# A change to a kernel

A Trainium2 kernel in raw Bass. Each change is traced through the code before it is run; then its result is given, and at the end why.

## The inputs

From the reference program:

~~~python
kernel_name = 'mk_flamingo_gated_d1_seqx_r4_c88f54'
~~~

The reference program's inputs, by name, type and shape:

~~~text
x: float32 [32, 112, 256]
ctx_1024: float32 [32, 375, 256]
g_xattn: float32 [1]
g_ffn: float32 [1]
L0_xattn_Wq: float32 [256, 256]
L0_xattn_bq: float32 [256]
L0_xattn_Wk: float32 [256, 256]
L0_xattn_bk: float32 [256]
L0_xattn_Wv: float32 [256, 256]
L0_xattn_bv: float32 [256]
L0_xattn_Wo: float32 [256, 256]
L0_xattn_bo: float32 [256]
L0_xattn_w1: float32 [64, 3]
L0_xattn_b1: float32 [64]
L0_xattn_w2: float32 [64, 64]
L0_xattn_b2: float32 [64]
L0_xattn_w3: float32 [1, 64]
L0_xattn_b3: float32 [1]
L0_ffn_w_gate: float32 [1024, 256]
L0_ffn_w_up: float32 [1024, 256]
L0_ffn_w_down: float32 [256, 1024]
~~~

## The kernel

This version passes the check below. Parts that the changes do not touch are left out, as marked.

~~~python
import math
from contextlib import ExitStack
import concourse.bass as bass
from concourse import mybir
F32 = mybir.dt.float32
BF16 = mybir.dt.bfloat16
ALU = mybir.AluOpType
ACT = mybir.ActivationFunctionType
AX = mybir.AxisListType
B, SQ, SK, D = 32, 112, 375, 256
H, DK = 16, 16
P = 128
C = D // P
HG = P // DK
KC = 3
KR = SK // KC
VW = 32
F = 1024
FC = F // P
DH = 64
LOG_T_MIN, LOG_T_MAX = math.log(0.1), math.log(10.0)
EPS = 1e-5
ROUND = 1.5 * 2.0 ** 23
FLT_MAX = 3.4028234663852886e38
PARTS = 3
K_STACK = [0, 1, 2, 0, 1, 0]
STACK = len(K_STACK) * DK
MROW = STACK
SLOTS = 8
RING = 4
BACK = 20
LOOP_FROM = 6
TURNS = (B - 2 - LOOP_FROM) // RING
def attention(nc, cst, x_d, ctx_d, qbounce, res, st2):
    es = ExitStack()
    with es:
        def sb(name, shape, dt=F32):
            return es.enter_context(nc.sbuf_tensor(name, shape, dt))
        def ps(name, shape, dt=F32):
            return es.enter_context(nc.psum_tensor(name, shape, dt))
        def sem(name):
            return es.enter_context(nc.semaphore(name))
# ... lines 43 to 49 left out
        ident, identb = sb("ident_sb", [P, P]), sb("identb_sb", [P, P], BF16)
        hmask = sb("hmask_sb", [P, HG])
        tgbo = sb("tgbo", [P, D])
        st1, mv = sb("st1", [SQ, B, 6]), sb("mv", [SQ, B, 2])
        rstd, vpe, sdev = sb("rstd", [SQ, B]), sb("vpe", [SQ, B]), sb("sdev", [SQ, B])
        ctxt = sb("ctxt", [P, RING, C, SK])
        xn, xnt = sb("xn", [SQ, D]), sb("xnt", [P, C, SQ])
# ... lines 57 to 63 left out
        nmp, nmr, nmt = sb("nmp", [SQ, PARTS, H], BF16), sb("nmr", [SQ, H]), sb("nmt", [PARTS * H, SQ], BF16)
# ... lines 65 to 73 left out
        rl, on, onn, ong = sb("rl", [SQ, H]), sb("on", [SQ, D]), sb("onn", [SQ, D]), sb("ong", [SQ, D])
# ... lines 75 to 77 left out
        RIDE, RIDE_M = KC * SQ, (KC + 1) * SQ
        p_o = ps("p_o", [P, H // 4, SQ])
        p_m = ps("p_m", [P, 512])
        s_gate = sem("s_gate")
        s_w, s_x, s_k = sem("s_weights"), sem("s_x_loaded"), sem("s_consts")
        s_ctx = [sem(f"s_ctx{i}") for i in range(RING)]
        s_pre = sem("s_setup_dve")
        s_prp, s_pra = sem("s_setup_pool"), sem("s_setup_act")
        s_xn, s_xt, s_xtc = sem("s_xn"), sem("s_xt"), sem("s_xt_copied")
# ... lines 87 to 95 left out
        s_h1, s_g1, s_h2, s_g2, s_h3, s_lt, s_ltx, s_c = (sem(f"s_mlp_{i}") for i in ("h1", "g1", "h2", "g2", "h3", "logt", "clip", "c"))
# ... lines 97 to 99 left out
        WEIGHTS = 15
        TGBO = 3
        def count(per_batch, n_s, j, extra=0):
            return per_batch * n_s + extra + (RING * per_batch) * j
        def ring_count(per_use, n_s, j, ring=RING):
            return per_use * (n_s // ring + 1) + (RING // ring * per_use) * j
        def pair_count(n_s, j):
            return n_s // 2 + 2 * j
        def held(engine, value):
            return value if isinstance(value, int) else engine.snap(value)
        ORDER = [(0, "K0"), (1, "K1"), (2, "OP"), (3, "H2"), (3, "Q"), (4, "V0"), (5, "V1"), (6, "OB")]
        RIDERS = {0: ["OT"], 1: ["XT", "MT"], 2: ["H1"], 3: ["H3"]}
        def active(piece, n):
            if piece in ("V0", "V1"):
                return 0 <= n < B
            if piece in ("XT", "K0", "K1", "Q"):
                return 0 <= n + 1 < B
            if piece == "MT":
                return 0 <= n - 1 < B
            if piece in ("H1", "H2", "H3"):
                return n % 2 == 0 and 2 <= n <= B
            if piece in ("OT", "OP"):
                return 0 <= n - 4 < B
            return 0 <= n - 3 < B
# ... lines 124 to 135 left out
        def before(piece, n, j):
            names = [q for _, q in ORDER]
            at = names.index(piece)
            while n >= -1:
                at -= 1
                if at < 0:
                    n, at = n - 1, len(names) - 1
                if n >= -1 and active(names[at], n):
                    return emptied(names[at], n, j)
            return None
        def timeline(engine, slot):
            for t in range(-SLOTS, SLOTS * LOOP_FROM):
                slot(t, 0)
            with engine.Fori(0, TURNS) as j:
                for u in range(SLOTS * RING):
                    slot(SLOTS * LOOP_FROM + u, j)
            for t in range(SLOTS * (LOOP_FROM + RING * TURNS), SLOTS * (B + 4)):
                slot(t, 0)
        block = es.enter_context(nc.Block())
        @block.sync
        def _(sp):
            sp.dma_start(res[:, :, :], x_d.rearrange("b s d -> s b d")).then_inc(s_x, 16)
            for i in range(2):
                sp.dma_start(ctxt[:, i], ctx_d[i].rearrange("(c p) k -> p c k", p=P)).then_inc(s_ctx[i], 16)
            for dst, name in ((wq, "wqt"), (wk, "wkt"), (wv, "wvt"), (wo, "wot")):
                sp.dma_start(dst[:, :, :], cst[name].rearrange("(c p) o -> p c o", p=P)).then_inc(s_w, 16)
            for dst, name in ((bq, "bq"), (bk, "bk"), (bv, "bv"), (bo, "bo"), (w2t, "w2t"), (w3b, "w3b"),
                              (b1, "b1"), (b2, "b2"), (b3, "b3"), (gx, "gx")):
                sp.dma_start(dst[:, :], cst[name]).then_inc(s_w, 16)
            sp.dma_start(w1b[:, :, :], cst["w1b"]).then_inc(s_w, 16)
            sp.dma_start(ident[:, :], cst["ident"]).then_inc(s_k, 16)
            sp.dma_start(hmask[:, :], cst["hmask"]).then_inc(s_k, 16)
            def slot(t, j):
                n, p = divmod(t, SLOTS)
                f = n + 1
                if p == 0 and n >= 0 and n + 2 < B:
                    src = ctx_d[held(sp, n + 2 + RING * j)]
                    if n >= 2:
                        sp.wait_ge(s_vmm, count(2, n - 2, j, 2))
                    sp.dma_start(ctxt[:, (n + 2) % RING], src.rearrange("(c p) k -> p c k", p=P)).then_inc(s_ctx[(n + 2) % RING], 16)
                if p == 1 and 0 <= n - 1 < B:
                    b = n - 1
                    sp.wait_ge(s_mtc, count(1, b, j, 1))
                    sp.dma_start(qst[b % RING][MROW:MROW + PARTS], nmt[:, :]).then_inc(s_mrow, 16)
                if p == 4 and f < B:
                    if f >= RING:
                        sp.wait_ge(s_st, count(2 * SLOTS, f - RING, j, 2 * SLOTS))
                        sp.sem_inc(s_gate, 1)
                    sp.wait_ge(s_kp2, count(2, f, j, 2))
                    for i, part in enumerate(K_STACK):
                        for c in range(C):
                            dst = kst[f % RING][i * DK:(i + 1) * DK].rearrange("d (h c) k -> d h c k", c=C)[:, :, c, :]
                            sp.dma_start(dst, kp[:, f % 2, c, part, :]).then_inc(s_kst[f % RING], 16)
                    sp.wait_ge(s_qp2, count(1, f, j, 1))
                    sp.dma_start(qbounce[f % RING].rearrange("r (p c) q -> p r (c q)", c=C),
                                 qp[:, f % 2].rearrange("p r c q -> p r (c q)")).then_inc(s_qd, 16)
                    sp.wait_ge(s_qd, count(16, f, j, 16))
                    for row, first in ((0, 0), (3, 1), (5, 2)):
                        src = qbounce[f % RING][first:PARTS].rearrange("r (d h) q -> (r d) (h q)", d=DK)
                        dst = qst[f % RING][row * DK:(row + PARTS - first) * DK].rearrange("p h q -> p (h q)")
                        sp.dma_start(dst, src).then_inc(s_qst[f % RING], 16)
            timeline(sp, slot)
        @block.gpsimd
        def _(pool):
            for i in range(RING):
                nc.gpsimd.memset(va[i][:, :, :, DK:VW], 1.0).then_inc(s_prp, 1)
                pool.wait_ge(s_prp, 2 * i + 1)
                nc.gpsimd.memset(kst[i][MROW:MROW + PARTS, :, :], 1.0).then_inc(s_prp, 1)
                pool.wait_ge(s_prp, 2 * i + 2)
            def slot(t, j):
                n, p = divmod(t, SLOTS)
                f, m = n + 1, n - 3
                if p == 0 and 0 <= n - 1 < B:
                    b = n - 1
                    src = nm[:, b % RING, :]
                    pool.wait_ge(s_max, count(SLOTS, b, j, SLOTS))
                    if b > 0:
                        pool.wait_ge(s_mt, count(1, b, j))
                    pool.sem_inc(s_gate, 1)
                    nc.gpsimd.tensor_scalar(nmp[:, 0], src, 1.0, 0.0, ALU.mult, ALU.add).then_inc(s_mpx, 1)
                    pool.wait_ge(s_mpx, count(3, b, j, 1))
                    nc.gpsimd.tensor_tensor(nmr[:, :], src, nmp[:, 0], ALU.subtract).then_inc(s_mpx, 1)
                    pool.wait_ge(s_mpx, count(3, b, j, 2))
                    pool.sem_inc(s_gate, 1)
                    nc.gpsimd.tensor_scalar(nmp[:, 1], nmr[:, :], 1.0, 0.0, ALU.mult, ALU.add).then_inc(s_mpx, 1)
                    pool.wait_ge(s_mpx, count(3, b, j, 3))
                    nc.gpsimd.tensor_tensor(nmp[:, 2], nmr[:, :], nmp[:, 1], ALU.subtract).then_inc(s_mp, 1)
                if p in (0, 1) and f < B:
                    c = p
                    pool.wait_ge(s_kr1, count(2, f, j, c + 1))
                    pool.sem_inc(s_gate, 1)
                    nc.gpsimd.tensor_scalar(kp[:, f % 2, c, 1], r1k[:, c], 1.0, 0.0, ALU.mult, ALU.add).then_inc(s_kp1, 1)
                    pool.wait_ge(s_kp1, count(2, f, j, c + 1))
                    nc.gpsimd.tensor_tensor(kp[:, f % 2, c, 2], r1k[:, c], kp[:, f % 2, c, 1], ALU.subtract).then_inc(s_kp2, 1)
                if p == 3 and f < B:
                    pool.wait_ge(s_qr1, count(2, f, j, 2))
                    pool.sem_inc(s_gate, 1)
                    nc.gpsimd.tensor_scalar(qp[:, f % 2, 1], r1q[:, :, :], 1.0, 0.0, ALU.mult, ALU.add).then_inc(s_qp1, 1)
                    pool.wait_ge(s_qp1, count(1, f, j, 1))
                    nc.gpsimd.tensor_tensor(qp[:, f % 2, 0], r1q[:, :, :], qp[:, f % 2, 1], ALU.subtract).then_inc(s_qp2, 1)
                if p == 6 and 0 <= m < B:
                    if m == 0:
                        pool.wait_ge(s_x, 16)
                        pool.wait_ge(s_pre, TGBO)
                    if m > 0:
                        pool.wait_ge(s_x2, count(1, m, j))
                    nc.gpsimd.tensor_tensor(xb[:, :], res[:, m + RING * j, :], tgbo[0:SQ, :], ALU.add).then_inc(s_xb, 1)
                    pool.wait_ge(s_on, count(1, m, j, 1))
                    pool.sem_inc(s_gate, 1)
                    nc.gpsimd.tensor_scalar(onn[:, :], on[:, :], 0.0, -FLT_MAX, ALU.min, ALU.max).then_inc(s_onx, 1)
                    nc.gpsimd.tensor_scalar(on[:, :], on[:, :], FLT_MAX, 0.0, ALU.min, ALU.max).then_inc(s_onx, 1)
                    if m > 0:
                        pool.wait_ge(s_ott, count(1, m, j))
                    pool.wait_ge(s_onx, count(2, m, j, 2))
                    nc.gpsimd.tensor_tensor(ong[:, :], onn[:, :], on[:, :], ALU.add).then_inc(s_ong, 1)
            timeline(pool, slot)
# ... lines 252 to 254 left out
            def chain(ins):
                steps[0] += 1
                ins.then_inc(s_pre, 1)
                dve.wait_ge(s_pre, steps[0])
# ... lines 259 to 315 left out
                    def upto(i):
                        dve.wait_ge(s_fx, 7 * (n // 2 - 1) + i + (7 * 2) * j)
# ... lines 318 to 375 left out
        def _(act):
# ... lines 377 to 380 left out
            def slot(t, j):
# ... lines 382 to 397 left out
                if p == 2 and f < B:
# ... lines 399 to 401 left out
                    for c in range(C):
                        last = nc.scalar.copy(xnt[:, c, :], p_t[c][:, RIDE:RIDE + SQ])
                    last.then_inc(s_xtc, 1)
                if p == 3 and pair:
                    act.wait_ge(s_h2, pair_count(n, j))
                    if n > 2:
                        act.wait_ge(s_h3, pair_count(n, j) - 1)
                    nc.scalar.activation(hid2[:, :], p_m[0:DH, 0:2 * H], ACT.Gelu, bias=b2[:, 0:1]).then_inc(s_g2, 1)
                if 0 <= t - 1 < SLOTS * B:
                    ne, pe_ = divmod(t - 1, SLOTS)
# ... lines 412 to 420 left out
                if 0 <= r < SLOTS * B:
# ... lines 422 to 424 left out
                    for i in range(2):
                        h = 2 * pr + i
                        act.wait_ge(s_st, count(2 * SLOTS, nr, j, h + 1))
                        if h == 0 and nr % 2 == 0:
                            act.wait_ge(s_c, nr // 2 + 1 + 2 * j)
                        nc.scalar.activation(pt[:, (2 * r + i) % 8], p_t[i][0:KR, 0:RIDE].rearrange("k (c q) -> k c q", c=KC), ACT.Exp,
                                             scale=ct[0:KR, nr % RING, h:h + 1]).then_inc(s_e2, 1)
                if p == 2 and pair:
                    act.wait_ge(s_h1, pair_count(n, j))
                    if n > 2:
                        act.wait_ge(s_h2, pair_count(n, j) - 1)
                    nc.scalar.activation(hid1[:, :], p_t[0][0:DH, RIDE:RIDE + 2 * H], ACT.Gelu, bias=b1[:, 0:1]).then_inc(s_g1, 1)
                if p == 3 and pair:
                    act.wait_ge(s_h3, pair_count(n, j))
                    nc.scalar.activation(lt[:, :], p_t[0][:, RIDE:RIDE + 2 * H], ACT.Identity, bias=b3[:, 0:1]).then_inc(s_lt, 1)
                if p == 4 and pair:
                    act.wait_ge(s_ltx, 3 * (n // 2) + 6 * j)
                    r0 = (n - 2) % RING
                    nc.scalar.activation(ct[:, r0:r0 + 2].rearrange("p b h -> p (b h)"), lt2[:, :], ACT.Exp, scale=-1.0).then_inc(s_c, 1)
                if p in (0, 1) and f < B:
                    c = p
# ... lines 446 to 457 left out
                if p == 5 and 0 <= m < B:
                    act.wait_ge(s_pv, count(4, m, j, 4))
                    if m > 0:
                        act.wait_ge(s_ob, count(1, m, j))
                    nc.scalar.copy(oa[:, :, :], p_o[:, :, :]).then_inc(s_oc, 1)
            timeline(act, slot)
        @block.tensor
        def _(pe):
            pe.wait_ge(s_pre, 11)
            def take(piece, n, j):
                free = before(piece, n, j)
                if free is not None:
                    pe.wait_ge(*free)
            def slot(t, j):
                n, p = divmod(t, SLOTS)
                f, m, m4 = n + 1, n - 3, n - 4
                mm = nc.tensor.matmul
                if p == 3 and active("H2", n):
                    take("H2", n, j)
                    pe.wait_ge(s_g1, pair_count(n, j))
                    pe.sem_inc(s_gate, 1)
                    mm(p_m[0:DH, 0:2 * H], w2t[:, :], hid1[:, :], start=True, stop=True).then_inc(s_h2, 1)
                if 0 <= t < SLOTS * B:
                    if p == 0:
# ... lines 482 to 503 left out
                if p == 3 and f < B:
                    take("Q", n, j)
                    pe.wait_ge(s_xtc, count(1, f, j, 1))
                    for c in range(C):
                        for k in range(C):
# ... lines 509 to 527 left out
                if 0 <= r < SLOTS * B:
                    nr, pr = divmod(r, SLOTS)
                    if pr == 0:
                        pe.wait_ge(s_mrow, count(16, nr, j, 16))
                        if nr == 0:
                            pe.wait_ge(s_prp, 2 * RING)
                    for i in range(2):
                        h = 2 * pr + i
# ... lines 536 to 547 left out
                if p == 1 and active("XT", n):
                    pe.wait_ge(s_xn, count(1, f, j, 1))
                    for c in range(C):
                        last = nc.tensor.transpose(p_t[c][:, RIDE:RIDE + SQ], xn[:, c * P:(c + 1) * P], ident[0:SQ, 0:SQ])
                    last.then_inc(s_xt, 1)
                if p == 1 and active("MT", n):
                    pe.wait_ge(s_mp, count(1, n - 1, j, 1))
                    pe.sem_inc(s_gate, 1)
                    nc.tensor.transpose(p_t[0].ap().bitcast(BF16)[0:PARTS * H, 2 * RIDE_M:2 * RIDE_M + SQ], nmp[:, :, :].rearrange("q r h -> q (r h)"),
                                        identb[0:SQ, 0:SQ]).then_inc(s_mt, 1)
                if p == 2 and active("H1", n):
                    pe.wait_ge(s_feat, pair_count(n, j))
# ... lines 560 to 562 left out
                    mm(hp, w1b[0:SQ, 1], nm[:, r0:r0 + 2].rearrange("q b h -> q (b h)"), start=False, stop=False)
                    mm(hp, w1b[0:SQ, 2], fd[:, :], start=False, stop=True).then_inc(s_h1, 1)
                if p == 3 and active("H3", n):
                    pe.wait_ge(s_g2, pair_count(n, j))
                    mm(p_t[0][:, RIDE:RIDE + 2 * H], w3b[:, :], hid2[:, :], start=True, stop=True).then_inc(s_h3, 1)
                g = r - 2
                if 0 <= g < SLOTS * B and g % 2 == 1:
# ... lines 570 to 582 left out
def ffn(nc, cst, res, st2, out_d):
    es = ExitStack()
    with es:
        def sb(name, shape, dt=F32):
            return es.enter_context(nc.sbuf_tensor(name, shape, dt))
        def ps(name, shape, dt=F32):
            return es.enter_context(nc.psum_tensor(name, shape, dt))
        def sem(name):
            return es.enter_context(nc.semaphore(name))
        WC = D * F // P
        wraw = [sb(f"wraw{i}", [P, WC]) for i in range(3)]
        wq8 = [sb(f"wq8_{i}", [P, WC], BF16) for i in range(3)]
        wsum, wtot = sb("wsum", [P, 3]), sb("wtot", [P, 3])
        wscale = sb("wscale", [P, 3])
        ones, identb, ident = sb("ones", [P, P]), sb("identb2", [P, P], BF16), sb("ident2", [P, P])
        gf, tgf, tgd = sb("gf_sb", [P, 1]), sb("tgf", [P, 1]), sb("tgd", [P, 1])
        mv, rstd, vpe, sdev = sb("mv2", [SQ, B, 2]), sb("rstd2", [SQ, B]), sb("vpe2", [SQ, B]), sb("sdev2", [SQ, B])
        xn = [sb(f"fxn{i}", [SQ, D]) for i in range(2)]
        xr = [sb(f"fxr{i}", [SQ, D]) for i in range(2)]
        xq = [sb(f"fxq{i}", [SQ, D], BF16) for i in range(2)]
        xqt = [sb(f"fxqt{i}", [P, C, SQ], BF16) for i in range(2)]
        sc = [sb(f"fsc{i}", [SQ, 12]) for i in range(2)]
        sg = [sb(f"fsg{i}", [SQ, F]) for i in range(2)]
        hh = [sb(f"fh{i}", [SQ, F]) for i in range(2)]
        hr = [sb(f"fhr{i}", [SQ, F]) for i in range(2)]
        hq = [sb(f"fhq{i}", [SQ, F], BF16) for i in range(2)]
        hqt = [sb(f"fhqt{i}", [P, FC, SQ], BF16) for i in range(2)]
        yo = [sb(f"fyo{i}", [SQ, D]) for i in range(2)]
        p_g, p_u = ps("p_g", [P, F]), ps("p_u", [P, F])
        p_xt = ps("p_xt", [P, C, SQ], BF16)
        p_ht = ps("p_ht", [P, FC, SQ], BF16)
        p_y = [ps(f"p_y{i}", [P, 512]) for i in range(2)]
        s_w, s_pre, s_pra, s_prp, s_tot = (sem(f"s_f_{i}") for i in ("weights", "setup_dve", "setup_act", "setup_pool", "wtotals"))
        s_xn, s_sx, s_xr, s_xc, s_xq, s_xt, s_xtc = (sem(f"s_f_{i}") for i in ("xn", "xscale", "xround", "xclip", "xquant", "xt", "xt_copied"))
        s_gu, s_sg, s_h, s_sh, s_hr, s_hc, s_hq = (sem(f"s_f_{i}") for i in ("gateup", "silu", "h", "hscale", "hround", "hclip", "hquant"))
        s_ht, s_htc, s_y, s_yo = (sem(f"s_f_{i}") for i in ("ht", "ht_copied", "down", "y"))
        s_out = [sem("s_f_out0"), sem("s_f_out1")]
        s_gate = sem("s_f_gate")
        block = es.enter_context(nc.Block())
        @block.sync
        def _(sp):
            sp.dma_start(wraw[0][:, :], cst["wgt"].rearrange("(c p) o -> p c o", p=P)).then_inc(s_w, 16)
            sp.dma_start(wraw[1][:, :], cst["wut"].rearrange("(c p) o -> p c o", p=P)).then_inc(s_w, 16)
            sp.dma_start(wraw[2][:, :], cst["wdt"].rearrange("(c p) o -> p c o", p=P)).then_inc(s_w, 16)
            sp.dma_start(ident[:, :], cst["ident"]).then_inc(s_w, 16)
            sp.dma_start(gf[:, :], cst["gf"]).then_inc(s_w, 16)
            with sp.Fori(0, B // 2) as j:
                for i in range(2):
                    sp.wait_ge(s_yo, 2 * j + (i + 1))
                    sp.dma_start(out_d[2 * j + i], yo[i][:, :]).then_inc(s_out[i], 16)
            for i in range(2):
                sp.wait_ge(s_out[i], 16 * (B // 2))
        @block.gpsimd
        def _(pool):
            nc.gpsimd.memset(ones[:, :], 1.0).then_inc(s_prp, 1)
            pool.wait_ge(s_pre, 4)
            for i in range(3):
                nc.gpsimd.tensor_scalar(wraw[i][:, :], wraw[i][:, :], wscale[:, i:i + 1], ROUND, ALU.mult, ALU.add).then_inc(s_prp, 1)
            for i in range(3):
                pool.wait_ge(s_prp, 2 + i)
                nc.gpsimd.tensor_scalar(wraw[i][:, :], wraw[i][:, :], -ROUND, 1.0, ALU.add, ALU.mult).then_inc(s_prp, 1)
            for i in range(3):
                pool.wait_ge(s_prp, 5 + i)
                nc.gpsimd.tensor_scalar(wq8[i][:, :], wraw[i][:, :], 1.0, -1.0, ALU.min, ALU.max).then_inc(s_prp, 1)
            with pool.Fori(0, B // 2) as j:
                for i in range(2):
                    n = 2 * j + i
                    pool.wait_ge(s_xr, n + 1)
                    pool.sem_inc(s_gate, 1)
                    nc.gpsimd.tensor_scalar(xr[i][:, :], xr[i][:, :], ROUND + 127.0, ROUND - 128.0, ALU.min, ALU.max).then_inc(s_xc, 1)
                    pool.wait_ge(s_hr, n + 1)
                    pool.sem_inc(s_gate, 1)
                    nc.gpsimd.tensor_scalar(hr[i][:, :], hr[i][:, :], ROUND + 127.0, ROUND - 128.0, ALU.min, ALU.max).then_inc(s_hc, 1)
        @block.vector
        def _(dve):
            steps = [0]
            def chain(ins):
                steps[0] += 1
                ins.then_inc(s_pre, 1)
                dve.wait_ge(s_pre, steps[0])
            dve.wait_ge(s_w, 80)
            for i in range(3):
                last = nc.vector.tensor_reduce(wsum[:, i:i + 1], wraw[i][:, :], axis=AX.X, op=ALU.add, apply_absolute_value=True)
            chain(last)
            nc.vector.tensor_copy(identb[:, :], ident[:, :])
            dve.wait_ge(s_tot, 1)
            chain(nc.vector.tensor_scalar(wtot[:, :], p_y[0][:, 0:3], 1.0 / (D * F), None, ALU.mult))
            chain(nc.vector.tensor_scalar(wtot[:, :], wtot[:, :], 1e-5, None, ALU.max))
            chain(nc.vector.reciprocal(wscale[:, :], wtot[:, :]))
            dve.wait_ge(s_pra, 1)
            chain(nc.vector.tensor_tensor(tgd[:, :], tgf[:, :], wtot[:, 2:3], ALU.mult))
            for b in range(B):
                last = nc.vector.bn_aggr(mv[:, b], st2[:, b])
            chain(last)
            chain(nc.vector.tensor_scalar(vpe[:, :], mv[:, :, 1], EPS, None, ALU.add))
            dve.wait_ge(s_pra, 2)
            chain(nc.vector.reciprocal(rstd[:, :], sdev[:, :]))
            with dve.Fori(0, B // 2) as j:
                for i in range(2):
                    n = 2 * j + i
                    s = sc[i]
                    nc.vector.tensor_scalar(xn[i][:, :], res[:, n, :], mv[:, n, 0:1], rstd[:, bass.ds(n, 1)], ALU.subtract, ALU.mult).then_inc(s_xn, 1)
                    dve.wait_ge(s_xn, 4 * n + 1)
                    nc.vector.tensor_reduce(s[:, 0:1], xn[i][:, :], axis=AX.X, op=ALU.max, apply_absolute_value=True).then_inc(s_xn, 1)
                    dve.wait_ge(s_xn, 4 * n + 2)
                    nc.vector.tensor_scalar(s[:, 1:2], s[:, 0:1], 1e-5, 1.0 / 127.0, ALU.max, ALU.mult).then_inc(s_xn, 1)
                    dve.wait_ge(s_xn, 4 * n + 3)
                    nc.vector.reciprocal(s[:, 2:3], s[:, 1:2]).then_inc(s_xn, 1)
                    nc.vector.tensor_scalar(s[:, 4:6], wtot[0:SQ, 0:2], s[:, 1:2], None, ALU.mult).then_inc(s_sx, 1)
                    dve.wait_ge(s_xc, n + 1)
                    nc.vector.tensor_scalar(xq[i][:, :], xr[i][:, :], -ROUND, None, ALU.add).then_inc(s_xq, 1)
                    dve.wait_ge(s_xt, n + 1)
                    nc.vector.tensor_copy(xqt[i][:, :, :], p_xt[:, :, :]).then_inc(s_xtc, 1)
                    dve.wait_ge(s_sg, n + 1)
                    nc.vector.scalar_tensor_tensor(out=hh[i][:, :], in0=p_u[0:SQ, :], scalar=s[:, 5:6], in1=sg[i][:, :],
                                                   op0=ALU.mult, op1=ALU.mult).then_inc(s_h, 1)
                    dve.wait_ge(s_h, 3 * n + 1)
                    nc.vector.tensor_reduce(s[:, 6:7], hh[i][:, :], axis=AX.X, op=ALU.max, apply_absolute_value=True).then_inc(s_h, 1)
                    dve.wait_ge(s_h, 3 * n + 2)
                    nc.vector.tensor_scalar(s[:, 7:8], s[:, 6:7], 1e-5, 1.0 / 127.0, ALU.max, ALU.mult).then_inc(s_h, 1)
                    dve.wait_ge(s_h, 3 * n + 3)
                    nc.vector.reciprocal(s[:, 8:9], s[:, 7:8]).then_inc(s_sh, 1)
                    nc.vector.tensor_scalar(s[:, 9:10], tgd[0:SQ, :], s[:, 7:8], None, ALU.mult)
                    dve.wait_ge(s_hc, n + 1)
                    nc.vector.tensor_scalar(hq[i][:, :], hr[i][:, :], -ROUND, None, ALU.add).then_inc(s_hq, 1)
                    dve.wait_ge(s_ht, n + 1)
                    nc.vector.tensor_copy(hqt[i][:, :, :], p_ht[:, :, :]).then_inc(s_htc, 1)
                    dve.wait_ge(s_y, n + 1)
                    dve.wait_ge(s_out[i], 16 * j)
                    nc.vector.scalar_tensor_tensor(out=yo[i][:, :], in0=p_y[i][0:SQ, 0:D], scalar=s[:, 9:10], in1=res[:, n, :],
                                                   op0=ALU.mult, op1=ALU.add).then_inc(s_yo, 1)
        @block.scalar
        def _(act):
            act.wait_ge(s_w, 80)
            nc.scalar.activation(tgf[:, :], gf[:, :], ACT.Tanh).then_inc(s_pra, 1)
            act.wait_ge(s_pre, 7)
            nc.scalar.activation(sdev[:, :], vpe[:, :], ACT.Sqrt).then_inc(s_pra, 1)
            with act.Fori(0, B // 2) as j:
                for i in range(2):
                    n = 2 * j + i
                    act.wait_ge(s_xn, 4 * n + 4)
                    nc.scalar.activation(xr[i][:, :], xn[i][:, :], ACT.Copy, scale=sc[i][:, 2:3], bias=ROUND).then_inc(s_xr, 1)
                    act.wait_ge(s_gu, n + 1)
                    act.wait_ge(s_sx, n + 1)
                    nc.scalar.activation(sg[i][:, :], p_g[0:SQ, :], ACT.Silu, scale=sc[i][:, 4:5]).then_inc(s_sg, 1)
                    act.wait_ge(s_sh, n + 1)
                    nc.scalar.activation(hr[i][:, :], hh[i][:, :], ACT.Copy, scale=sc[i][:, 8:9], bias=ROUND).then_inc(s_hr, 1)
        @block.tensor
        def _(pe):
            pe.wait_ge(s_pre, 1)
            pe.wait_ge(s_prp, 1)
            nc.tensor.matmul(p_y[0][:, 0:3], ones[:, :], wsum[:, :], start=True, stop=True).then_inc(s_tot, 1)
            pe.wait_ge(s_prp, 10)
            pe.wait_ge(s_pre, 2)
            with pe.Fori(0, B // 2) as j:
                for i in range(2):
                    n = 2 * j + i
                    pe.wait_ge(s_xq, n + 1)
                    for c in range(C):
                        last = nc.tensor.transpose(p_xt[:, c, :], xq[i][:, c * P:(c + 1) * P], identb[0:SQ, 0:SQ])
                    last.then_inc(s_xt, 1)
                    pe.wait_ge(s_xtc, n + 1)
                    for w, dst in ((0, p_g), (1, p_u)):
                        for hf in range(2):
                            for k in range(C):
                                last = nc.tensor.matmul(dst[0:SQ, hf * 512:(hf + 1) * 512], xqt[i][:, k, :],
                                                        wq8[w][:, k * F + hf * 512:k * F + (hf + 1) * 512], start=(k == 0), stop=(k == C - 1))
                    last.then_inc(s_gu, 1)
                    pe.wait_ge(s_hq, n + 1)
                    for c in range(FC):
                        last = nc.tensor.transpose(p_ht[:, c, :], hq[i][:, c * P:(c + 1) * P], identb[0:SQ, 0:SQ])
                    last.then_inc(s_ht, 1)
                    pe.wait_ge(s_htc, n + 1)
                    for k in range(FC):
                        last = nc.tensor.matmul(p_y[i][0:SQ, 0:D], hqt[i][:, k, :], wq8[2][:, k * D:(k + 1) * D], start=(k == 0), stop=(k == FC - 1))
                    last.then_inc(s_y, 1)
def gated_block(nc, x_d, ctx_d, cst, out_d):
    qbounce = nc.dram_tensor("qbounce", (RING, PARTS, DK * H, SQ), BF16).ap()
    with nc.sbuf_tensor("res", [SQ, B, D], F32) as res, nc.sbuf_tensor("st2", [SQ, B, 6], F32) as st2:
        attention(nc, cst, x_d, ctx_d, qbounce, res, st2)
        ffn(nc, cst, res, st2, out_d)
def kernel(x, ctx_1024, g_xattn, g_ffn, L0_xattn_Wq, L0_xattn_bq, L0_xattn_Wk, L0_xattn_bk, L0_xattn_Wv, L0_xattn_bv,
# ... lines 765 to 769 left out
    def rows(a, n=P):
        a = np.asarray(a).reshape(-1)
        return np.broadcast_to(a, (n, a.size))
    def by_tile(w):
        w = np.asarray(w)
        return w.reshape(HG, C, DK, -1).transpose(1, 2, 0, 3).reshape(D, -1)
    arrays = {
# ... lines 777 to 786 left out
        "ident": np.eye(P, dtype=np.float32), "hmask": np.tile(np.eye(HG, dtype=np.float32), (DK, 1)),
# ... lines 788 to 790 left out
    aps = {k[:-5]: nc.dram_tensor(k, a.shape, mybir.dt.from_np(a.dtype), kind="ExternalInput").ap() for k, a in arrays.items()}
    out = nc.dram_tensor("out_dram", (B, SQ, D), F32, kind="ExternalOutput").ap()
# ... lines 793 to 795 left out
~~~

## The check

Each version is built for the chip and then run in the instruction-level simulator with its race detector on. The run must end, and the outputs must be finite and agree with the reference within bounds. A version can fail by a data race, a semaphore race, a deadlock, NaN or inf, wrong values, a read of memory that it has not written, or a refusal by the build. The simulator fills memory that was never written with NaN and refuses most reads of bytes that still belong to an earlier tile. The race detector takes semaphore waits and drains, with what follows from them, as order. Queue order serves between TensorE's matmuls and transposes, except in the row-tile case below; on another engine it does not order a compute instruction's write after an earlier compute instruction's read, whatever the distance. It also counts as data races, when nothing orders them, two engines on one PSUM bank and 32-partition quadrant, reads included; two matmuls from different row tiles of one tiling mode into one bank and quadrant; and two Pool instructions in which different Q7 cores both read or both write the same 16 partitions, the cores being counted from each operand's start partition. A wait on an engine's compute instruction covers its earlier compute instructions. Most reads of SBUF or PSUM bytes last written under another tensor's name are refused, padding included.

## Change 1, to the kernel above

~~~diff
--- before.py
+++ after.py
@@ -590,6 +590,7 @@
         def sem(name):
             return es.enter_context(nc.semaphore(name))
         WC = D * F // P
+        HF = F // 2
         wraw = [sb(f"wraw{i}", [P, WC]) for i in range(3)]
         wq8 = [sb(f"wq8_{i}", [P, WC], BF16) for i in range(3)]
         wsum, wtot = sb("wsum", [P, 3]), sb("wtot", [P, 3])
@@ -597,165 +598,251 @@
         ones, identb, ident = sb("ones", [P, P]), sb("identb2", [P, P], BF16), sb("ident2", [P, P])
         gf, tgf, tgd = sb("gf_sb", [P, 1]), sb("tgf", [P, 1]), sb("tgd", [P, 1])
         mv, rstd, vpe, sdev = sb("mv2", [SQ, B, 2]), sb("rstd2", [SQ, B]), sb("vpe2", [SQ, B]), sb("sdev2", [SQ, B])
+        nmr = sb("nmr2", [SQ, B])
+        xmax, xsc, xinv, gus = sb("xmax", [SQ, B]), sb("xsc", [SQ, B]), sb("xinv", [SQ, B]), sb("gus", [SQ, B, 2])
+        hmax, hsc, hinv, ysc = sb("hmax", [SQ, B]), sb("hsc", [SQ, B]), sb("hinv", [SQ, B]), sb("ysc", [SQ, B])
         xn = [sb(f"fxn{i}", [SQ, D]) for i in range(2)]
         xr = [sb(f"fxr{i}", [SQ, D]) for i in range(2)]
         xq = [sb(f"fxq{i}", [SQ, D], BF16) for i in range(2)]
         xqt = [sb(f"fxqt{i}", [P, C, SQ], BF16) for i in range(2)]
-        sc = [sb(f"fsc{i}", [SQ, 12]) for i in range(2)]
         sg = [sb(f"fsg{i}", [SQ, F]) for i in range(2)]
         hh = [sb(f"fh{i}", [SQ, F]) for i in range(2)]
         hr = [sb(f"fhr{i}", [SQ, F]) for i in range(2)]
         hq = [sb(f"fhq{i}", [SQ, F], BF16) for i in range(2)]
         hqt = [sb(f"fhqt{i}", [P, FC, SQ], BF16) for i in range(2)]
         yo = [sb(f"fyo{i}", [SQ, D]) for i in range(2)]
-        p_g, p_u = ps("p_g", [P, F]), ps("p_u", [P, F])
+        p_g, p_u = ([ps(f"p_{n}{i}", [P, HF]) for i in range(2)] for n in "gu")
         p_xt = ps("p_xt", [P, C, SQ], BF16)
         p_ht = ps("p_ht", [P, FC, SQ], BF16)
         p_y = [ps(f"p_y{i}", [P, 512]) for i in range(2)]
-        s_w, s_pre, s_pra, s_prp, s_tot = (sem(f"s_f_{i}") for i in ("weights", "setup_dve", "setup_act", "setup_pool", "wtotals"))
-        s_xn, s_sx, s_xr, s_xc, s_xq, s_xt, s_xtc = (sem(f"s_f_{i}") for i in ("xn", "xscale", "xround", "xclip", "xquant", "xt", "xt_copied"))
-        s_gu, s_sg, s_h, s_sh, s_hr, s_hc, s_hq = (sem(f"s_f_{i}") for i in ("gateup", "silu", "h", "hscale", "hround", "hclip", "hquant"))
+        s_w = [sem(f"s_f_{i}") for i in ("gate_weights", "up_weights", "down_weights")]
+        s_c, s_pre, s_pra, s_prp, s_tot = (sem(f"s_f_{i}") for i in ("constants", "setup_dve", "setup_act", "setup_pool", "wtotals"))
+        s_xn, s_xmx, s_xsc, s_xinv, s_xr, s_xq, s_xt, s_xtc = (sem(f"s_f_{i}") for i in (
+            "xn", "xmax", "xscale", "xinverse", "xround", "xquant", "xt", "xt_copied"))
+        s_g, s_u, s_sg, s_h, s_hmx, s_hsc, s_hinv, s_hr, s_hq = (sem(f"s_f_{i}") for i in (
+            "gated", "up", "silu", "h", "hmax", "hscale", "hinverse", "hround", "hquant"))
         s_ht, s_htc, s_y, s_yo = (sem(f"s_f_{i}") for i in ("ht", "ht_copied", "down", "y"))
         s_out = [sem("s_f_out0"), sem("s_f_out1")]
-        s_gate = sem("s_f_gate")
+        s_gate = sem("s_ffn_gate")
+        XN, XMAX, XROUND, XT, GU, SILU, MUL, HROUND, HT, HTC, DOWN, OUT = 5, 4, 3, 2, 1, 1, 0, -1, -2, -2, -2, -3
+        FIRST, LAST = -XN, B - OUT
+        FROM = 3
+        TURNS2 = (B - XN - FROM) // 2
+        def timeline(engine, slot):
+            for s in range(FIRST, FROM):
+                slot(s, 0)
+            with engine.Fori(0, TURNS2) as j:
+                for u in range(2):
+                    slot(FROM + u, 2 * j)
+            for s in range(FROM + 2 * TURNS2, LAST):
+                slot(s, 0)
         block = es.enter_context(nc.Block())
         @block.sync
         def _(sp):
-            sp.dma_start(wraw[0][:, :], cst["wgt"].rearrange("(c p) o -> p c o", p=P)).then_inc(s_w, 16)
-            sp.dma_start(wraw[1][:, :], cst["wut"].rearrange("(c p) o -> p c o", p=P)).then_inc(s_w, 16)
-            sp.dma_start(wraw[2][:, :], cst["wdt"].rearrange("(c p) o -> p c o", p=P)).then_inc(s_w, 16)
-            sp.dma_start(ident[:, :], cst["ident"]).then_inc(s_w, 16)
-            sp.dma_start(gf[:, :], cst["gf"]).then_inc(s_w, 16)
-            with sp.Fori(0, B // 2) as j:
-                for i in range(2):
-                    sp.wait_ge(s_yo, 2 * j + (i + 1))
-                    sp.dma_start(out_d[2 * j + i], yo[i][:, :]).then_inc(s_out[i], 16)
+            for i, name in enumerate(("wgt", "wut", "wdt")):
+                sp.dma_start(wraw[i][:, :], cst[name].rearrange("(c p) o -> p c o", p=P)).then_inc(s_w[i], 16)
+            sp.dma_start(ident[:, :], cst["ident"]).then_inc(s_c, 16)
+            sp.dma_start(gf[:, :], cst["gf"]).then_inc(s_c, 16)
+            def slot(s, o):
+                n = s + OUT
+                if 0 <= n < B:
+                    out = out_d[n + o]
+                    sp.wait_ge(s_yo, n + 1 + o)
+                    sp.dma_start(out, yo[n % 2][:, :]).then_inc(s_out[n % 2], 16)
+            timeline(sp, slot)
             for i in range(2):
                 sp.wait_ge(s_out[i], 16 * (B // 2))
         @block.gpsimd
         def _(pool):
             nc.gpsimd.memset(ones[:, :], 1.0).then_inc(s_prp, 1)
-            pool.wait_ge(s_pre, 4)
-            for i in range(3):
-                nc.gpsimd.tensor_scalar(wraw[i][:, :], wraw[i][:, :], wscale[:, i:i + 1], ROUND, ALU.mult, ALU.add).then_inc(s_prp, 1)
-            for i in range(3):
-                pool.wait_ge(s_prp, 2 + i)
-                nc.gpsimd.tensor_scalar(wraw[i][:, :], wraw[i][:, :], -ROUND, 1.0, ALU.add, ALU.mult).then_inc(s_prp, 1)
-            for i in range(3):
-                pool.wait_ge(s_prp, 5 + i)
-                nc.gpsimd.tensor_scalar(wq8[i][:, :], wraw[i][:, :], 1.0, -1.0, ALU.min, ALU.max).then_inc(s_prp, 1)
-            with pool.Fori(0, B // 2) as j:
-                for i in range(2):
-                    n = 2 * j + i
-                    pool.wait_ge(s_xr, n + 1)
-                    pool.sem_inc(s_gate, 1)
-                    nc.gpsimd.tensor_scalar(xr[i][:, :], xr[i][:, :], ROUND + 127.0, ROUND - 128.0, ALU.min, ALU.max).then_inc(s_xc, 1)
-                    pool.wait_ge(s_hr, n + 1)
-                    pool.sem_inc(s_gate, 1)
-                    nc.gpsimd.tensor_scalar(hr[i][:, :], hr[i][:, :], ROUND + 127.0, ROUND - 128.0, ALU.min, ALU.max).then_inc(s_hc, 1)
         @block.vector
         def _(dve):
-            steps = [0]
-            def chain(ins):
-                steps[0] += 1
+            def chain(ins, value):
                 ins.then_inc(s_pre, 1)
-                dve.wait_ge(s_pre, steps[0])
-            dve.wait_ge(s_w, 80)
-            for i in range(3):
-                last = nc.vector.tensor_reduce(wsum[:, i:i + 1], wraw[i][:, :], axis=AX.X, op=ALU.add, apply_absolute_value=True)
-            chain(last)
-            nc.vector.tensor_copy(identb[:, :], ident[:, :])
-            dve.wait_ge(s_tot, 1)
-            chain(nc.vector.tensor_scalar(wtot[:, :], p_y[0][:, 0:3], 1.0 / (D * F), None, ALU.mult))
-            chain(nc.vector.tensor_scalar(wtot[:, :], wtot[:, :], 1e-5, None, ALU.max))
-            chain(nc.vector.reciprocal(wscale[:, :], wtot[:, :]))
-            dve.wait_ge(s_pra, 1)
-            chain(nc.vector.tensor_tensor(tgd[:, :], tgf[:, :], wtot[:, 2:3], ALU.mult))
+                dve.wait_ge(s_pre, value)
             for b in range(B):
                 last = nc.vector.bn_aggr(mv[:, b], st2[:, b])
-            chain(last)
-            chain(nc.vector.tensor_scalar(vpe[:, :], mv[:, :, 1], EPS, None, ALU.add))
+            chain(last, 1)
+            chain(nc.vector.tensor_scalar(vpe[:, :], mv[:, :, 1], EPS, None, ALU.add), 2)
+            dve.wait_ge(s_pra, 1)
+            chain(nc.vector.reciprocal(rstd[:, :], sdev[:, :]), 3)
+            chain(nc.vector.scalar_tensor_tensor(out=nmr[:, :], in0=mv[:, :, 0], scalar=-1.0, in1=rstd[:, :], op0=ALU.mult, op1=ALU.mult), 4)
+            for i in range(3):
+                dve.wait_ge(s_w[i], 16)
+                last = nc.vector.tensor_reduce(wsum[:, i:i + 1], wraw[i][:, :], axis=AX.X, op=ALU.add, apply_absolute_value=True)
+            chain(last, 5)
+            dve.wait_ge(s_tot, 1)
+            chain(nc.vector.tensor_scalar(wtot[:, :], p_y[0][:, 0:3], 1.0 / (D * F), None, ALU.mult), 6)
+            chain(nc.vector.tensor_scalar(wtot[:, :], wtot[:, :], 1e-5, None, ALU.max), 7)
+            chain(nc.vector.reciprocal(wscale[:, :], wtot[:, :]), 8)
+            dve.wait_ge(s_c, 32)
+            nc.vector.tensor_copy(identb[:, :], ident[:, :])
             dve.wait_ge(s_pra, 2)
-            chain(nc.vector.reciprocal(rstd[:, :], sdev[:, :]))
-            with dve.Fori(0, B // 2) as j:
-                for i in range(2):
-                    n = 2 * j + i
-                    s = sc[i]
-                    nc.vector.tensor_scalar(xn[i][:, :], res[:, n, :], mv[:, n, 0:1], rstd[:, bass.ds(n, 1)], ALU.subtract, ALU.mult).then_inc(s_xn, 1)
-                    dve.wait_ge(s_xn, 4 * n + 1)
-                    nc.vector.tensor_reduce(s[:, 0:1], xn[i][:, :], axis=AX.X, op=ALU.max, apply_absolute_value=True).then_inc(s_xn, 1)
-                    dve.wait_ge(s_xn, 4 * n + 2)
-                    nc.vector.tensor_scalar(s[:, 1:2], s[:, 0:1], 1e-5, 1.0 / 127.0, ALU.max, ALU.mult).then_inc(s_xn, 1)
-                    dve.wait_ge(s_xn, 4 * n + 3)
-                    nc.vector.reciprocal(s[:, 2:3], s[:, 1:2]).then_inc(s_xn, 1)
-                    nc.vector.tensor_scalar(s[:, 4:6], wtot[0:SQ, 0:2], s[:, 1:2], None, ALU.mult).then_inc(s_sx, 1)
-                    dve.wait_ge(s_xc, n + 1)
-                    nc.vector.tensor_scalar(xq[i][:, :], xr[i][:, :], -ROUND, None, ALU.add).then_inc(s_xq, 1)
-                    dve.wait_ge(s_xt, n + 1)
-                    nc.vector.tensor_copy(xqt[i][:, :, :], p_xt[:, :, :]).then_inc(s_xtc, 1)
-                    dve.wait_ge(s_sg, n + 1)
-                    nc.vector.scalar_tensor_tensor(out=hh[i][:, :], in0=p_u[0:SQ, :], scalar=s[:, 5:6], in1=sg[i][:, :],
-                                                   op0=ALU.mult, op1=ALU.mult).then_inc(s_h, 1)
-                    dve.wait_ge(s_h, 3 * n + 1)
-                    nc.vector.tensor_reduce(s[:, 6:7], hh[i][:, :], axis=AX.X, op=ALU.max, apply_absolute_value=True).then_inc(s_h, 1)
-                    dve.wait_ge(s_h, 3 * n + 2)
-                    nc.vector.tensor_scalar(s[:, 7:8], s[:, 6:7], 1e-5, 1.0 / 127.0, ALU.max, ALU.mult).then_inc(s_h, 1)
-                    dve.wait_ge(s_h, 3 * n + 3)
-                    nc.vector.reciprocal(s[:, 8:9], s[:, 7:8]).then_inc(s_sh, 1)
-                    nc.vector.tensor_scalar(s[:, 9:10], tgd[0:SQ, :], s[:, 7:8], None, ALU.mult)
-                    dve.wait_ge(s_hc, n + 1)
-                    nc.vector.tensor_scalar(hq[i][:, :], hr[i][:, :], -ROUND, None, ALU.add).then_inc(s_hq, 1)
-                    dve.wait_ge(s_ht, n + 1)
-                    nc.vector.tensor_copy(hqt[i][:, :, :], p_ht[:, :, :]).then_inc(s_htc, 1)
-                    dve.wait_ge(s_y, n + 1)
-                    dve.wait_ge(s_out[i], 16 * j)
-                    nc.vector.scalar_tensor_tensor(out=yo[i][:, :], in0=p_y[i][0:SQ, 0:D], scalar=s[:, 9:10], in1=res[:, n, :],
-                                                   op0=ALU.mult, op1=ALU.add).then_inc(s_yo, 1)
+            chain(nc.vector.tensor_tensor(tgd[:, :], tgf[:, :], wtot[:, 2:3], ALU.mult), 9)
+            for i in range(3):
+                dve.wait_ge(s_pra, 3 + i)
+                chain(nc.vector.tensor_scalar(wq8[i][:, :], wraw[i][:, :], -ROUND, 1.0, ALU.add, ALU.min), 10 + 2 * i)
+                chain(nc.vector.tensor_scalar(wq8[i][:, :], wq8[i][:, :], -1.0, None, ALU.max), 11 + 2 * i)
+            def slot(s, o):
+                n = s + MUL
+                if 0 <= n < B:
+                    for hf in range(2):
+                        dve.wait_ge(s_sg, 2 * n + hf + 1 + 2 * o)
+                        dve.wait_ge(s_u, 2 * n + hf + 1 + 2 * o)
+                        if hf == 0 and n >= 2:
+                            dve.wait_ge(s_hr, n - 1 + o)
+                        nc.vector.scalar_tensor_tensor(out=hh[n % 2][:, hf * HF:(hf + 1) * HF], in0=p_u[hf][0:SQ, :], scalar=gus[:, n + o, 1:2],
+                                                       in1=sg[n % 2][:, hf * HF:(hf + 1) * HF], op0=ALU.mult, op1=ALU.mult).then_inc(s_h, 1)
+                n = s + XMAX
+                if 0 <= n < B:
+                    dve.wait_ge(s_xn, n + 1 + o)
+                    nc.vector.tensor_reduce(xmax[:, bass.ds(n + o, 1)], xn[n % 2][:, :], axis=AX.X, op=ALU.max, apply_absolute_value=True).then_inc(s_xmx, 1)
+                n = s + MUL
+                if 0 <= n < B:
+                    dve.wait_ge(s_h, 2 * n + 2 + 2 * o)
+                    nc.vector.tensor_reduce(hmax[:, bass.ds(n + o, 1)], hh[n % 2][:, :], axis=AX.X, op=ALU.max, apply_absolute_value=True).then_inc(s_hmx, 1)
+                n = s + XMAX
+                if 0 <= n < B:
+                    dve.wait_ge(s_xmx, n + 1 + o)
+                    nc.vector.tensor_scalar(xsc[:, bass.ds(n + o, 1)], xmax[:, bass.ds(n + o, 1)], 1e-5, 1.0 / 127.0, ALU.max, ALU.mult).then_inc(s_xsc, 1)
+                n = s + MUL
+                if 0 <= n < B:
+                    dve.wait_ge(s_hmx, n + 1 + o)
+                    nc.vector.tensor_scalar(hsc[:, bass.ds(n + o, 1)], hmax[:, bass.ds(n + o, 1)], 1e-5, 1.0 / 127.0, ALU.max, ALU.mult).then_inc(s_hsc, 1)
+                n = s + XMAX
+                if 0 <= n < B:
+                    dve.wait_ge(s_xsc, n + 1 + o)
+                    nc.vector.tensor_scalar(gus[:, n + o, :], wtot[0:SQ, 0:2], xsc[:, bass.ds(n + o, 1)], None, ALU.mult)
+                    nc.vector.reciprocal(xinv[:, bass.ds(n + o, 1)], xsc[:, bass.ds(n + o, 1)]).then_inc(s_xinv, 1)
+                n = s + MUL
+                if 0 <= n < B:
+                    dve.wait_ge(s_hsc, n + 1 + o)
+                    nc.vector.tensor_tensor(ysc[:, bass.ds(n + o, 1)], tgd[0:SQ, :], hsc[:, bass.ds(n + o, 1)], ALU.mult)
+                    nc.vector.reciprocal(hinv[:, bass.ds(n + o, 1)], hsc[:, bass.ds(n + o, 1)]).then_inc(s_hinv, 1)
+                n = s + HROUND
+                if 0 <= n < B:
+                    dve.wait_ge(s_hr, n + 1 + o)
+                    if n >= 2:
+                        dve.wait_ge(s_ht, n - 1 + o)
+                    nc.vector.tensor_scalar(hq[n % 2][:, :], hr[n % 2][:, :], -ROUND, 127.0, ALU.add, ALU.min).then_inc(s_hq, 1)
+                n = s + XROUND
+                if 0 <= n < B:
+                    dve.wait_ge(s_xr, n + 1 + o)
+                    if n >= 2:
+                        dve.wait_ge(s_xt, n - 1 + o)
+                    nc.vector.tensor_scalar(xq[n % 2][:, :], xr[n % 2][:, :], -ROUND, 127.0, ALU.add, ALU.min).then_inc(s_xq, 1)
+                n = s + OUT
+                if 0 <= n < B:
+                    dve.wait_ge(s_y, n + 1 + o)
+                    if n >= 2:
+                        dve.wait_ge(s_out[n % 2], 16 * (n // 2) + 8 * o)
+                    nc.vector.scalar_tensor_tensor(out=yo[n % 2][:, :], in0=p_y[n % 2][0:SQ, 0:D], scalar=ysc[:, bass.ds(n + o, 1)],
+                                                   in1=res[:, n + o, :], op0=ALU.mult, op1=ALU.add).then_inc(s_yo, 1)
+            timeline(dve, slot)
         @block.scalar
         def _(act):
-            act.wait_ge(s_w, 80)
+            act.wait_ge(s_pre, 2)
+            nc.scalar.activation(sdev[:, :], vpe[:, :], ACT.Sqrt).then_inc(s_pra, 1)
+            act.wait_ge(s_c, 32)
             nc.scalar.activation(tgf[:, :], gf[:, :], ACT.Tanh).then_inc(s_pra, 1)
-            act.wait_ge(s_pre, 7)
-            nc.scalar.activation(sdev[:, :], vpe[:, :], ACT.Sqrt).then_inc(s_pra, 1)
-            with act.Fori(0, B // 2) as j:
-                for i in range(2):
-                    n = 2 * j + i
-                    act.wait_ge(s_xn, 4 * n + 4)
-                    nc.scalar.activation(xr[i][:, :], xn[i][:, :], ACT.Copy, scale=sc[i][:, 2:3], bias=ROUND).then_inc(s_xr, 1)
-                    act.wait_ge(s_gu, n + 1)
-                    act.wait_ge(s_sx, n + 1)
-                    nc.scalar.activation(sg[i][:, :], p_g[0:SQ, :], ACT.Silu, scale=sc[i][:, 4:5]).then_inc(s_sg, 1)
-                    act.wait_ge(s_sh, n + 1)
-                    nc.scalar.activation(hr[i][:, :], hh[i][:, :], ACT.Copy, scale=sc[i][:, 8:9], bias=ROUND).then_inc(s_hr, 1)
+            act.wait_ge(s_pre, 8)
+            for i in range(3):
+                nc.scalar.activation(wraw[i][:, :], wraw[i][:, :], ACT.Copy, scale=wscale[:, i:i + 1], bias=ROUND).then_inc(s_pra, 1)
+            def slot(s, o):
+                n = s + XROUND
+                if 0 <= n < B:
+                    act.wait_ge(s_xinv, n + 1 + o)
+                    if n >= 2:
+                        act.wait_ge(s_xq, n - 1 + o)
+                    act.sem_inc(s_gate, 1)
+                    nc.scalar.activation(xr[n % 2][:, :], xn[n % 2][:, :], ACT.Copy, scale=xinv[:, bass.ds(n + o, 1)], bias=ROUND).then_inc(s_xr, 1)
+                n = s + XN
+                if 0 <= n < B:
+                    if n >= 2:
+                        act.wait_ge(s_xr, n - 1 + o)
+                    act.sem_inc(s_gate, 1)
+                    nc.scalar.activation(xn[n % 2][:, :], res[:, n + o, :], ACT.Identity, scale=rstd[:, bass.ds(n + o, 1)],
+                                         bias=nmr[:, bass.ds(n + o, 1)]).then_inc(s_xn, 1)
+                n = s + HROUND
+                if 0 <= n < B:
+                    act.wait_ge(s_hinv, n + 1 + o)
+                    if n >= 2:
+                        act.wait_ge(s_hq, n - 1 + o)
+                    act.sem_inc(s_gate, 1)
+                    nc.scalar.activation(hr[n % 2][:, :], hh[n % 2][:, :], ACT.Copy, scale=hinv[:, bass.ds(n + o, 1)], bias=ROUND).then_inc(s_hr, 1)
+                n = s + HTC
+                if 0 <= n < B:
+                    act.wait_ge(s_ht, n + 1 + o)
+                    if n >= 2:
+                        act.wait_ge(s_y, n - 1 + o)
+                    nc.scalar.copy(hqt[n % 2][:, :, :], p_ht[:, :, :]).then_inc(s_htc, 1)
+                n = s + XT
+                if 0 <= n < B:
+                    act.wait_ge(s_xt, n + 1 + o)
+                    if n >= 2:
+                        act.wait_ge(s_u, 2 * n - 2 + 2 * o)
+                    nc.scalar.copy(xqt[n % 2][:, :, :], p_xt[:, :, :]).then_inc(s_xtc, 1)
+                n = s + SILU
+                if 0 <= n < B:
+                    for hf in range(2):
+                        act.wait_ge(s_g, 2 * n + hf + 1 + 2 * o)
+                        if n >= 2 and hf == 0:
+                            act.wait_ge(s_h, 2 * n - 2 + 2 * o)
+                        act.sem_inc(s_gate, 1)
+                        nc.scalar.activation(sg[n % 2][:, hf * HF:(hf + 1) * HF], p_g[hf][0:SQ, :], ACT.Silu, scale=gus[:, n + o, 0:1]).then_inc(s_sg, 1)
+            timeline(act, slot)
         @block.tensor
         def _(pe):
-            pe.wait_ge(s_pre, 1)
+            pe.wait_ge(s_pre, 5)
             pe.wait_ge(s_prp, 1)
             nc.tensor.matmul(p_y[0][:, 0:3], ones[:, :], wsum[:, :], start=True, stop=True).then_inc(s_tot, 1)
-            pe.wait_ge(s_prp, 10)
-            pe.wait_ge(s_pre, 2)
-            with pe.Fori(0, B // 2) as j:
-                for i in range(2):
-                    n = 2 * j + i
-                    pe.wait_ge(s_xq, n + 1)
+            pe.wait_ge(s_pre, 9)
+            def product(dst, wm, lhs, hf):
+                for k in range(C):
+                    last = nc.tensor.matmul(dst[0:SQ, :], lhs[:, k, :], wq8[wm][:, k * F + hf * HF:k * F + (hf + 1) * HF],
+                                            start=(k == 0), stop=(k == C - 1))
+                return last
+            def slot(s, o):
+                n = s + HT
+                if 0 <= n < B:
+                    pe.wait_ge(s_hq, n + 1 + o)
+                    if n > 0:
+                        pe.wait_ge(s_htc, n + o)
+                    for c in range(FC):
+                        last = nc.tensor.transpose(p_ht[:, c, :], hq[n % 2][:, c * P:(c + 1) * P], identb[0:SQ, 0:SQ])
+                    last.then_inc(s_ht, 1)
+                n = s + XT
+                if 0 <= n < B:
+                    pe.wait_ge(s_xq, n + 1 + o)
+                    if n > 0:
+                        pe.wait_ge(s_xtc, n + o)
                     for c in range(C):
-                        last = nc.tensor.transpose(p_xt[:, c, :], xq[i][:, c * P:(c + 1) * P], identb[0:SQ, 0:SQ])
+                        last = nc.tensor.transpose(p_xt[:, c, :], xq[n % 2][:, c * P:(c + 1) * P], identb[0:SQ, 0:SQ])
                     last.then_inc(s_xt, 1)
-                    pe.wait_ge(s_xtc, n + 1)
-                    for w, dst in ((0, p_g), (1, p_u)):
-                        for hf in range(2):
-                            for k in range(C):
-                                last = nc.tensor.matmul(dst[0:SQ, hf * 512:(hf + 1) * 512], xqt[i][:, k, :],
-                                                        wq8[w][:, k * F + hf * 512:k * F + (hf + 1) * 512], start=(k == 0), stop=(k == C - 1))
-                    last.then_inc(s_gu, 1)
-                    pe.wait_ge(s_hq, n + 1)
-                    for c in range(FC):
-                        last = nc.tensor.transpose(p_ht[:, c, :], hq[i][:, c * P:(c + 1) * P], identb[0:SQ, 0:SQ])
-                    last.then_inc(s_ht, 1)
-                    pe.wait_ge(s_htc, n + 1)
+                n = s + GU
+                if 0 <= n < B:
+                    pe.wait_ge(s_xtc, n + 1 + o)
+                    if n == 0:
+                        pe.wait_ge(s_pre, 13)
+                    for hf in range(2):
+                        if n > 0:
+                            pe.wait_ge(s_sg, 2 * n + hf - 1 + 2 * o)
+                        product(p_g[hf], 0, xqt[n % 2], hf).then_inc(s_g, 1)
+                    for hf in range(2):
+                        if n > 0:
+                            pe.wait_ge(s_h, 2 * n + hf - 1 + 2 * o)
+                        product(p_u[hf], 1, xqt[n % 2], hf).then_inc(s_u, 1)
+                n = s + DOWN
+                if 0 <= n < B:
+                    pe.wait_ge(s_htc, n + 1 + o)
+                    if n == 0:
+                        pe.wait_ge(s_pre, 15)
+                    if n >= 2:
+                        pe.wait_ge(s_yo, n - 1 + o)
                     for k in range(FC):
-                        last = nc.tensor.matmul(p_y[i][0:SQ, 0:D], hqt[i][:, k, :], wq8[2][:, k * D:(k + 1) * D], start=(k == 0), stop=(k == FC - 1))
+                        last = nc.tensor.matmul(p_y[n % 2][0:SQ, 0:D], hqt[n % 2][:, k, :], wq8[2][:, k * D:(k + 1) * D], start=(k == 0), stop=(k == FC - 1))
                     last.then_inc(s_y, 1)
+            timeline(pe, slot)
 def gated_block(nc, x_d, ctx_d, cst, out_d):
     qbounce = nc.dram_tensor("qbounce", (RING, PARTS, DK * H, SQ), BF16).ap()
     with nc.sbuf_tensor("res", [SQ, B, D], F32) as res, nc.sbuf_tensor("st2", [SQ, B, 6], F32) as st2:
~~~

### Trace

1. Hunks in order.
   - Names: `HF`=512; new `nmr`, `xmax`, `xsc`, `xinv`, `gus`, `hmax`, `hsc`, `hinv`, `ysc`; `sc` is dropped.
   - PSUM: `p_g`, `p_u` become two half tensors each.
   - Semaphores: `s_w` is split by weight, `s_c` holds the constants, many are renamed.
   - A `timeline` with stage offsets: prologue s=-5..2, `Fori` with `TURNS2`=(32-5-3)//2=12, epilogue s=27..34.
   - SP: output DMAs go through `slot`.
   - Pool: only the memset of `ones` stays.
   - DVE: reordered setup, pipelined slot.
   - ACT: weight rounding, xn, both PSUM copies.
   - PE: pipelined slot.

2. PSUM. `p_g` and `p_u` halves are 512*4=2048 B, one bank each, four in all. `p_xt` is 2*112*2=448 B, `p_ht` is 8*112*2=1792 B, and `p_y` is two banks. The total is 8 banks. It fits, and no two of these tensors share a bank.

3. Setup order. `chain` values run 1..9, then 10..15, matching 15 increments of `s_pre`, all from DVE. ACT increments `s_pra`: Sqrt 1, Tanh 2, weights 3..5. DVE waits 1 before `rstd`, 2 before `tgd`, `3 + i` before each `wq8`. `s_c` needs 32 from two DMAs, so both have landed; each `s_w[i]` needs 16 from its one DMA. ACT rewrites `wraw` after `s_pre` 8, past the reduces at 5. PE waits 5 for `wsum`, 9 for `identb` and for the `wtot` read of `p_y[0]`, 13 for `wq8[0..1]`, 15 for `wq8[2]`. All are closed by those waits.

4. Removed blocks. The Pool clip and its `s_xc`, `s_hc` waits are gone. DVE now reads `xr` and `hr` after `s_xr`, `s_hr`. The lower clip at -128 disappears, but the scale is max/127, so magnitudes round to about 127 at most. `ALU.min` with 127.0 remains. Values look unaffected.

5. Does the pipeline deadlock? At slot s: PE HT of n=s-2 needs `s_hq` from DVE slot s-1. XT of n=s+2 needs `s_xq` from DVE slot s-1. GU of n=s+1 needs `s_xtc` from ACT slot s-1 and `s_h` of item s from DVE slot s. DVE MUL of item s needs `s_sg` and `s_u` from slot s-1. DOWN of n=s-2 needs `s_htc` from ACT slot s, which needs HT at PE slot s, earlier on PE. ACT XROUND of s+3 needs `s_xinv` from DVE slot s-1, and HROUND of s-1 needs `s_hinv` from DVE slot s-1. DVE XROUND and HROUND need ACT slot s. DVE OUT of s-3 needs `s_y` from PE slot s-1. Every edge goes backwards or to an earlier position, with no cycle.

6. Guards inside the loop. `slot(FROM + u, 2 * j)` passes s=3 or 4, so the Python tests such as `if n >= 2` see the base n, not n+o. Base values: XN 8,9; XMAX 7,8; XROUND 6,7; XT 5,6; GU and SILU 4,5; MUL 3,4; HROUND 2,3; HT, HTC, DOWN 1,2; OUT 0,1. Guards through HROUND hold. HT's `n > 0` holds for 1 and 2. HTC and DOWN lose their `n >= 2` guard on base 1, that is for odd items 1,3,..,23; OUT loses it on both base values.

7. HTC without `s_y` on odd items: can ACT overwrite `hqt[1]` for item 3 while DOWN of item 1 reads it? HTC of 3 waits `s_ht` 4. PE issues DOWN of 1 in slot 3 and HT of 3 in slot 5, so that wait covers the earlier matmuls. The Trainium skill states that TensorE matmuls complete in program order. This lost wait is harmless.

8. DOWN without `s_yo` on odd items: can PE write `p_y[1]` for item 3 (slot 5) while DVE OUT of item 1 (slot 4) reads it? In PE slot 5, GU of item 6 comes before DOWN and waits `s_h` 2*6+0-1=11, the first half of item 5 in DVE slot 5, issued after OUT of item 1. A wait on that instruction covers it. Ordered as well.

9. OUT without `s_out`: the line is `dve.wait_ge(s_out[n % 2], 16 * (n // 2) + 8 * o)` under `if n >= 2`. The prologue reaches OUT with n=-8..-1, so none is issued. Turn j=0 does items 0 and 1, where no wait is right. Turn j=1 does items 2 and 3 with base n=0 and 1, so again no wait is emitted. SP issues `sp.dma_start(out, yo[n % 2][:, :])` for item 0 after `s_yo` 1, reading `yo[0]`. DVE for item 2 writes `yo[0]` after `s_y` 3.
   Does another wait imply that item 0's DMA has ended? `s_out` is incremented only by these DMAs. It is waited on only by that guarded line and by SP's final `16 * (B // 2)`. PE, ACT and DVE waits in slots 3 to 5 name only compute semaphores. SP's wait on `s_yo` orders the read after the write of item 0, not before the write of item 2. The question stays open to the failure: a DMA read and a DVE write of `yo[0]` have no order.

10. Extent. The same holds on every later turn to j=11, items 22 and 23, on both buffers. In the epilogue s=27 gives n=24, with a wait for 192 = 12 DMAs*16, correct but too late. The Trainium skill says a DMA has landed only once its full semaphore increment has arrived; issue or elapsed time is no substitute.

11. Remaining places. `xn[n%2]` rewritten for item s+5: its earlier reader, the reduce of s+3, is covered by `s_xinv` waited in the same ACT slot, and XROUND by `s_xr`. `hh` rewrite waits `s_hr` of item n-2, and `hinv` already covers the max reduce. `sg` rewrite waits `s_h` 2n-2. `xqt` rewrite waits `s_u` 2n-2, past all its matmuls. `p_xt` and `p_ht` rewrites wait for `s_xtc`, `s_htc`. `gus` is written in slot n-4 and read in slot n, behind waits of later DVE increments. `ysc` is read three slots after its write. These close.

12. Weighing. Setup, banks, and the two other lost guards hold. The unordered reuse of `yo` is present on every schedule, from item 2 on, as no semaphore path reaches back from the output DMA. Values might still come out right if the DMAs are quick, but the race detector goes by order. Forecast: a data race between the output DMA's read of `yo` and the DVE write two items later.

Verdict before the run: it fails with a data race (chance of passing: 4 in 100).

### Result

The version failed with a data race.

~~~text
RaceCondition: Single-core race (core 0)
WRITE(fyo0) without proper synchronization with prior op READ(fyo0) that updates s_f_out0 to 16, but this WRITE only waited on s_f_out0 >= 0. The prior op is SDMA packets on HWDGE queue of SP (qSPDynamicHW) engines 0,1,2,3,4,5,6,7,8,9,10,11,12,13,14,15 (#599 on engine 0).
Prior Instruction I-6403 :  SP DMACopy out=[dt.float32@out_dram_set:R[SP_tmp_6401][[256, 112], [1, 256]], R64[SP_bcreg1_lo:SP_bcreg1_hi]] in=[dt.float32@fyo0_set:[[256, 112], [1, 256]], R64[SP_bcreg1_lo:SP_bcreg1_hi]] queue=qSPDynamicHW mode=Copy oob_is_err=True cce_op=AluOpType.bypass single_packet=False ant_dge_precooked=True  update:S[s_f_out0]+=16
Current Instruction I-6707 : DVE TensorScalarPtr out=[dt.float32@fyo0_set:[[256, 112], [1, 256]]] in=[dt.float32@p_y0_set:[[512, 112], [1, 256]], dt.float32@ysc_set:R[DVE_tmp_6710][[32, 112], [1, 1]], dt.float32@res_set:R[DVE_tmp_6716][[8192, 112], [1, 256]]] op0=AluOpType.mult reverse0=False op1=AluOpType.add reverse1=False apply_transpose=False is_tensor_scalar_addr=False is_scalar_tensor_tensor=True is_tensor_tensor_scan=False negate_second_output=False  update:S[s_f_y]++1
~~~

## Trying a fix

Step 9 found it: I-6403 is the output DMA reading `fyo0`, I-6707 the DVE write of `yo[0]`, and "only waited on s_f_out0 >= 0" is the wait lost under `if n >= 2`. The repair must emit that wait on every turn; steps 7 and 8 cover the sibling guards.

~~~diff
--- before.py
+++ after.py
@@ -735,6 +735,5 @@
                 if 0 <= n < B:
                     dve.wait_ge(s_y, n + 1 + o)
-                    if n >= 2:
-                        dve.wait_ge(s_out[n % 2], 16 * (n // 2) + 8 * o)
+                    dve.wait_ge(s_out[n % 2], 16 * (n // 2) + 8 * o)
                     nc.vector.scalar_tensor_tensor(out=yo[n % 2][:, :], in0=p_y[n % 2][0:SQ, 0:D], scalar=ysc[:, bass.ds(n + o, 1)],
                                                    in1=res[:, n + o, :], op0=ALU.mult, op1=ALU.add).then_inc(s_yo, 1)
~~~

With base n of 0 or 1 and o = 2j, the wait asks for 16j: nothing on turn 0, then every earlier DMA of that buffer. Item n+o-2 was handed to SP two slots before, so no cycle arises. The next DMA on the semaphore follows this write, so the count is exact. The remaining risk is a later fault that the race hid, or rounding differences in the values; the other reuse guards close on recount. Chance of passing: 90 in 100.

The patched version passed the check.

The patched version passed the check, which confirms the cause; it was not run on a chip. The patch cures the fault: from the second turn on, each loop write of `yo` now waits for the DMA two items back, and only that unsafe overlap goes. HTC and DOWN still lose their `n >= 2` guards on base 1. Other waits order them today; `n >= 1` there would make both explicit, though no run tested that.

## Why change 1 failed

The deciding rule is the Trainium skill's, from its DMA page: a DMA is finished only once its full semaphore increment has arrived. Before the change the loop waited unconditionally, with `dve.wait_ge(s_out[i], 16 * j)`, before each write of `yo[i]`. Unordered overwriting can harm a chip's output too; not run.

The trace in hindsight. The forecast was right. Steps 6 and 9 decided it. Step 11 has one false phrase: `gus` "read in slot n" is true of the DVE multiply, but the `ACT.Silu` read of `gus[:, n + o, 0:1]` is in slot n-1, since SILU is 1; the write in slot n-4 still precedes it. Step 12's "from item 2 on" is too wide: the unordered writes are those of items 2 to 23, since the epilogue emits the wait from item 24, as step 10 says. The recounts of steps 7, 8 and 10 hold (`s_h` 11 is item 5's first half; 192 is 12 DMAs). The patched version leaves the lost guards of HTC and DOWN as they were and passed, which agrees with steps 7 and 8. No deciding step rested on left-out lines.

To carry over. When a software pipeline's slot function is traced once inside a hardware loop, evaluate each Python guard with the base index of that loop, for every stage, the lowest offsets first. Where a guard drops a buffer-reuse wait that later turns need, check that another wait or an explicit drain orders the reuse; if none does, emit the wait in the loop.
